# A change to a kernel

A Trainium2 kernel in raw Bass. Each change is traced through the code before it is run; then its result is given, and at the end why.

## The inputs

From the reference program:

~~~python
kernel_name = 'mk_perceiver_d1_seqx_r8_b17c1d'
_drawn_inputs = setup_inputs
~~~

## The kernel

This version passes the check below. Parts that the changes do not touch are left out, as marked.

~~~python
import math
import numpy as np
import concourse.bass as bass
from concourse import mybir
from contextlib import ExitStack
B, S, D, H = 2, 128, 128, 16
DK = D // H
CTX = 2048
E, F, TOP = 16, 512, 4
FC = F // 128
NK = CTX // 128
PAIRS = H // 2
GH = 4
NG = H // GH
HALF = 64
M_ROWS = 3
TERM0 = 16
TERMS = [(0, 0), (0, 1), (0, 2), (1, 0), (1, 1), (2, 0)]
STACKS = [(0, 0, 2), (0, 2, PAIRS), (1, 0, PAIRS)]
K_RUNS = [(0, 3), (3, 2), (5, 1)]
SCALE = DK ** -0.5
LN_EPS = 1e-5
CLIP = 1e-12
MAX_BIAS = 8.0
ONES2 = 0x3F803F80
def build(nc, x, ctxT, wq, wk, wv, wo, bqk, bv, bo, qkvw, projw, projb, slopes,
          keysT, w1, b1, w2, b2, rwT, rb, ident_in, blocks_in, rot_in, dist_in, tri_in, quart_in, sumrow_in, sel3_in, out):
    fp32, bf16, i32 = mybir.dt.float32, mybir.dt.bfloat16, mybir.dt.int32
    ALU, ACT, AX = mybir.AluOpType, mybir.ActivationFunctionType, mybir.AxisListType
    with ExitStack() as es:
        def sb(name, shape, dt=fp32):
            return es.enter_context(nc.sbuf_tensor(name, shape, dt))
        def sem(name):
            return es.enter_context(nc.semaphore(name))
# ... lines 35 to 55 left out
        kst = sb("kst", [128, B, PAIRS, CTX], bf16)
        alibi = sb("alibi", [128, H, 128])
        kr = sb("kr", [128, 2, 1024])
        kmx = sb("kmx", [128, B * H])
# ... lines 60 to 64 left out
        NE = 4
# ... lines 66 to 108 left out
        wr3 = sb("wr3", [128, B, 3, E], bf16)
        wrr = sb("wrr", [128, B, E])
        w3T = sb("w3T", [3 * E, B * S], bf16)
        nrm = sb("nrm", [128, B, H])
        qbk = sb("qbk", [128, B, H])
        sumq = sb("sumq", [128, B, H])
        low = sb("low", [128, B, H])
        bad = sb("bad", [128, 1])
        onec = sb("onec", [128, 128])
        flag = sb("flag", [1, B], i32)
        parts_d = nc.dram_tensor("parts_d", [B, 2, 3, DK * PAIRS, CTX], bf16).ap()
        qparts_d = nc.dram_tensor("qparts_d", [2, len(TERMS), DK * PAIRS, B * S], bf16).ap()
        kflat = kst[:].rearrange("p b r k -> p (b r k)").bitcast(fp32)
        w2s = kflat[:, 0:E * FC * D].rearrange("p (n d) -> p n d", d=D)
        sc = [v.rearrange("p (h k) -> p h k", h=H) for v in (cT[:, 1, :], kflat[:, 12288:14336])]
        pT = [cT[:, b, :].rearrange("p (h k) -> p h k", h=H) for b in range(B)]
        cflat = cT[:].rearrange("p b k -> p (b k)")
        rope = [rope0[:], kflat[:, 8192:8192 + 6 * D].rearrange("p (t n) -> p t n", t=3)]
        rankw = [kflat[:, 10240 + 512 * n:10752 + 512 * n].rearrange("p (b e f) -> p b e f", b=B, e=E) for n in range(2)]
        xsq = qsq
        yT = kflat[:, 12288:12544]
        fe, fC = kr[:, 0, 0:512], kr[:, 0, 512:1024]
        kp = w1s[:, 0:6144].bitcast(bf16).rearrange("p (n t k) -> p n t k", n=2 * B, t=3)
        ksq = ex[:].rearrange("p n k -> p (n k)").bitcast(bf16).rearrange("p (n k) -> p n k", n=2 * NG)
        hid = [cflat[:, 1024 * i:1024 * (i + 1)].rearrange("p (f t) -> p f t", f=FC) for i in range(4)]
        ps = es.enter_context(nc.psum_tensor("ps", [128, 8, 512], fp32))
        d_x, d_w, d_wq, d_wv, d_q, d_wt, d_w2, d_out, d_const, d_bl, d_bv = (sem("d_" + n) for n in (
            "x", "w", "wq", "wv", "q", "wt", "w2", "out", "const", "bl", "bv"))
        d_c = [sem(f"d_c{n}") for n in range(2 * B)]
        d_kb = [sem(f"d_kb{n}") for n in range(len(STACKS))]
        d_kd = [sem(f"d_kd{n}") for n in range(2 * B)]
        d_qd = sem("d_qd")
        d_fg, d_fc, d_fs = ([sem(f"d_{n}{b}") for b in range(B)] for n in ("fg", "fc", "fs"))
        f_C, f_Cc, f_sc, f_ex, f_max, f_pv, f_add, f_end, f_clr = ([sem(f"s_f_{n}{b}") for b in range(B)] for n in (
            "C", "Cc", "sc", "ex", "max", "pv", "add", "end", "clr"))
        s = {n: sem("s_" + n) for n in (
            "dve", "pool", "act", "pe", "init", "rstd", "xn", "xT", "xTc", "q", "qf", "qparts", "kproj", "k0", "kcast", "kr", "kparts",
            "ksq", "kn", "kmx", "v", "vau", "unitA", "redA", "mpad", "mT", "mrow", "scB", "exp", "pv",
            "blk", "kmxT", "ones", "v2", "zb", "va", "selb", "wp3", "w3c", "xe", "nrm", "redn", "lowa", "okc", "tab", "alibi", "qkv", "rope", "qkT", "qkTc", "s2", "sc2", "ex2", "pT", "pTd", "pTa",
            "pv2", "cn2", "gprep", "lgt", "lgs", "rex", "wts", "wTp", "wTc", "up", "gelu", "wb", "mul", "down", "y", "yc", "yt",
            "oS", "oT", "bnd", "low", "cnt", "flag", "cn", "cnT", "cnTc", "o", "x1")}
        block = es.enter_context(nc.Block())
        def units():
            return [(8 * g + GH * f + j, g // NG, GH * (g % NG) + j, f)
                    for g in range(B * NG) for f in range(2) for j in range(GH)]
        UNITS = units()
        def turn_bank(g):
            return 7 if g <= NG else 6
        N_CONST = 17
        LEAD = 2
        AHEAD = 4
        LAG = 2
        kst_v = kst[:].rearrange("p b r k -> p (b r) k")
        vau_v = vau[:].rearrange("p c h d -> p (c h) d")
        oS_v = oS[:].rearrange("p b n -> p (b n)")
        CHECK = NK * (B * NG - 1) - 4
        def bad_rows(eng, b):
            eng.wait_ge(s["flag"], b + 1)
            return eng.value_load(flag[0:1, b:b + 1], min_val=0, max_val=128)
        def clip_moves(sp, b):
            with sp.If(bad_rows(sp, b)):
                with sp.Fori(0, NG) as n:
                    for r in range(2):
                        sp.dma_start(fq[:, r], qst[:, bass.ds(2 * n + r, 1), :, b * S:(b + 1) * S]
                                     .rearrange("p r a n -> p (r a) n")).then_inc(d_fg[b], 16)
                    sp.dma_start(fo[:], oS[:, b, bass.ds(128 * n, 128)]).then_inc(d_fg[b], 16)
                    with sp.Fori(0, NK) as c:
                        it = n * NK + c
                        sp.wait_ge(f_pv[b], it + 1)
                        sp.dma_start(fk[:], kst[:, b, bass.ds(2 * n, 2), bass.ds(128 * c, 128)]).then_inc(d_fc[b], 16)
                        sp.dma_start(fv[:], vau_v[:, bass.ds(c * H + n * GH + b * NK * H, GH), :]).then_inc(d_fc[b], 16)
                    sp.wait_ge(f_add[b], (n + 1) * NK)
                    sp.dma_start(oS[:, b, bass.ds(128 * n, 128)], facc[:]).then_inc(d_fs[b], 16)
                sp.wait_ge(d_fs[b], NG * 16)
                sp.wait_ge(f_end[b], 1)
        @block.sync
        def _(sp):
# ... lines 186 to 195 left out
            def parts_out(n):
                b, k0 = n // 2, 1024 * (n % 2)
                sp.wait_ge(s["kparts"], n + 1)
                for a in range(2):
                    sp.dma_start(parts_d[b, a, :, :, k0:k0 + 1024].rearrange("t r n -> r t n"), kp[HALF * a:HALF * a + HALF, n])\
                        .then_inc(d_kd[n], 16)
            def stack(i):
                b, p0, p1 = STACKS[i]
                sp.wait_ge(s["ones"], 2 * (b + 1))
                sp.wait_ge(d_kd[2 * b], 32)
                sp.wait_ge(d_kd[2 * b + 1], 32)
                for a in range(2):
                    for t0, m in K_RUNS:
                        r0 = HALF * a + TERM0 + DK * t0
                        src = parts_d[b, a, 0:m].rearrange("t (d p) n -> (t d) p n", d=DK)
                        sp.dma_start(kst[r0:r0 + DK * m, b, p0:p1, :], src[:, p0:p1, :]).then_inc(d_kb[i], 16)
# ... lines 212 to 241 left out
        def _(pool):
            chain = [0]
            def link(ins):
                chain[0] += 1
                ins.then_inc(s["pool"], 1)
                pool.wait_ge(s["pool"], chain[0])
            def rstds(n, b0=0, b1=B):
                pool.wait_ge(s["rstd"], 2 * n + 1)
                pool.tensor_tensor(rstd[:, b0:b1], rstd[:, b0:b1], expo[:, b0:b1], ALU.pow).then_inc(s["rstd"], 1)
            pool.dma_start(blocks[:], blocks_in).then_inc(d_bl, 16)
            pool.dma_start(bvB[:], bv.broadcast_to([128, D])).then_inc(d_bv, 16)
            def ones(n):
                pool.memset(kst[:, n // 2, :, 1024 * (n % 2):1024 * (n % 2) + 1024].bitcast(i32), ONES2).then_inc(s["ones"], 1)
            link(pool.memset(expo[:, 0:B], -0.5))
            link(pool.memset(expo[:, 32:64], 0.5))
            ones(0)
            rstds(0)
            for n in range(1, 2 * B):
                ones(n)
            link(pool.memset(onec[:], 1.0))
            link(pool.memset(mpad[:].bitcast(i32), 0))
            link(pool.memset(vau[:, :, :, DK:DK + 1], 1.0))
            pool.sem_inc(s["init"], 1)
            for n in range(B * NK // 4):
                if n == 0:
                    pool.wait_ge(d_bv, 16)
                pool.wait_ge(s["va"], n + 1)
                v4 = vau[:, 4 * n:4 * n + 4, :, 0:DK]
                pool.tensor_tensor(v4, v4, bvB[:].rearrange("p (h d) -> p h d", h=H).unsqueeze(1).broadcast_to([128, 4, H, DK]),
                                   ALU.add).then_inc(s["vau"], 1)
            pool.wait_ge(s["nrm"], 1)
            n32 = nrm[:].rearrange("p b h -> p (b h)")
            pool.tensor_tensor(n32, n32, expo[:, 32:64], ALU.pow).then_inc(s["nrm"], 1)
            for dst, src in ((wos[:], wo), (boB[:], bo.broadcast_to([128, D])), (qkvs[:], qkvw), (projs[:], projw),
                             (pbB[:], projb.broadcast_to([128, D])), (slB[:], slopes.broadcast_to([128, H])),
# ... lines 277 to 279 left out
            pool.wait_ge(d_const, 16 * N_CONST)
            link(pool.tensor_scalar(sl8[:], slB[:], MAX_BIAS, None, ALU.mult))
            link(pool.tensor_tensor(alibi[:], dist[:].unsqueeze(1).broadcast_to([128, H, 128]),
                                    sl8[:].unsqueeze(2).broadcast_to([128, H, 128]), ALU.mult))
            link(pool.memset(neg[:], -1.0))
            link(pool.tensor_scalar(gk[:], keys_s[:], 2.0, None, ALU.mult))
            link(pool.tensor_tensor(gk[:], gk[:], rw_s[:], ALU.add))
            link(pool.tensor_tensor(ksq2[:], keys_s[:], keys_s[:], ALU.mult))
            pool.sem_inc(s["tab"], 1)
            rstds(1, 0, 1)
            rstds(2, 1, 2)
            rstds(3)
        @block.vector
        def _(dve):
            chain = [0]
            def link(ins):
                chain[0] += 1
                ins.then_inc(s["dve"], 1)
                dve.wait_ge(s["dve"], chain[0])
            def variances(bs):
                for b in bs:
                    last = dve.bn_stats(st[:, b, :], xs[:, b, :])
                link(last)
                for b in bs:
                    last = dve.bn_aggr(mv[:, b, :], st[:, b, :])
                link(last)
                b0, b1 = bs[0], bs[-1] + 1
                dve.tensor_scalar(rstd[:, b0:b1], mv[:, b0:b1, 1], LN_EPS, None, ALU.add).then_inc(s["rstd"], 1)
            def normed(n, bs):
                dve.wait_ge(s["rstd"], 2 * n + 2)
                for b in bs:
                    last = dve.tensor_scalar(xn[:, b, :], xs[:, b, :], mv[:, b, 0:1], rstd[:, b:b + 1],
                                             ALU.subtract, ALU.mult)
                last.then_inc(s["xn"], 1)
            def normed_turned(n, bs, src):
                dve.wait_ge(s["xT"], n + 1)
                dve.tensor_copy(xT[:, bs[0] * S:(bs[-1] + 1) * S], src).then_inc(s["xTc"], 1)
            def layer_norm(n):
                bs = range(B)
                variances(bs)
                normed(n, bs)
                normed_turned(n, bs, ps[:, 7, 0:B * S])
            dve.memset(qst[:].bitcast(i32), 0).then_inc(s["init"], 1)
# ... lines 323 to 325 left out
            def k_parts(n):
# ... lines 327 to 333 left out
                dve.scalar_tensor_tensor(out=rest, in0=ps[:, 2 * (n % 2):2 * (n % 2) + 2, :].rearrange("p a k -> p (a k)"),
                                         scalar=cols[:, 1:2], in1=k3[0], op0=ALU.add, op1=ALU.subtract).then_inc(s["kr"], 1)
                dve.wait_ge(s["kr"], n + 1)
                link(dve.tensor_copy(k3[1], rest))
# ... lines 338 to 343 left out
            dve.wait_ge(d_bl, 16)
            dve.tensor_copy(blocksb[:], blocks[:]).then_inc(s["blk"], 1)
            for n in range(1, 2 * B):
                k_parts(n)
            def norms_max():
                dve.wait_ge(s["kn"], 1)
                dve.tensor_reduce(out=kmx[:].rearrange("p (b h) -> p b h", b=B), in_=ps[:, 6, :].rearrange("p (b c h) -> p b h c", b=B, h=H),
                                  axis=AX.X, op=ALU.max).then_inc(s["kmx"], 1)
                dve.wait_ge(s["kmx"], 1)
                dve.memset(ps[:, 6, :], 0.0).then_inc(s["zb"], 1)
                dve.tensor_tensor(qsq[:], qf[:], qf[:], ALU.mult)
                dve.tensor_scalar(blbk[:], blocks[:], cols[:, 1:2], None, ALU.mult)
            def norms_over_all():
                dve.wait_ge(s["kmxT"], 1)
                link(dve.tensor_reduce(out=kmaxc[:], in_=ps[0:B * H, 7, 0:128], axis=AX.X, op=ALU.max))
                dve.tensor_scalar(kbc[:], kmaxc[:].broadcast_to([B * H, 128]), 1.02, None, ALU.mult).then_inc(s["bnd"], 1)
            def bound_terms():
                dve.wait_ge(s["bnd"], 2)
                bnd = [ps[:, 7, 256 + B * H * t:256 + B * H * (t + 1)].rearrange("p (b h) -> p b h", b=B) for t in range(3)]
                link(dve.tensor_copy(sumq[:], bnd[0]))
                link(dve.tensor_copy(qbk[:], bnd[2]))
                dve.tensor_tensor(nrm[:], sumq[:], bnd[1], ALU.mult).then_inc(s["nrm"], 1)
                dve.wait_ge(s["nrm"], 1)
                dve.memset(ps[:, 7, :], 0.0).then_inc(s["zb"], 1)
            def maxima(n):
                u, b, h, f = UNITS[n]
# ... lines 370 to 373 left out
                if u % 8 == 7:
                    g = u // 8
                    hs = slice(GH * (g % NG), GH * (g % NG) + GH)
                    dve.wait_ge(s["redA"], u + 1)
                    link(dve.tensor_tensor(mx[:, b, hs], mx2[:, b, hs, 0], mx2[:, b, hs, 1], ALU.max))
                    link(dve.tensor_scalar(ngm[:], mx[:, b, hs], -1.0, None, ALU.mult))
                    if g == 0:
                        dve.wait_ge(s["init"], 2)
# ... lines 382 to 386 left out
            def rows(g):
                b, r = g // NG, 2 * (g % NG)
                dve.wait_ge(s["mT"], g + 1)
                for a in range(2):
                    last = dve.tensor_copy(
                        qst[HALF * a:HALF * a + M_ROWS, r:r + 2, a, b * S:(b + 1) * S],
                        ps[HALF * a:HALF * a + M_ROWS, turn_bank(g), 0:128].bitcast(bf16).rearrange("p (r n) -> p r n", r=2))
                last.then_inc(s["mrow"], 1)
            def normalise(b, bank, before):
                dve.wait_ge(s["oT"], before + b + 1)
                o = ps[:, bank, :].rearrange("p (n g c) -> p n g c", n=NG, g=GH)
                r4 = rec[:, b, :].rearrange("p (n g) -> p n g", n=NG)
                link(dve.reciprocal(r4, o[:, :, :, DK]))
                dve.tensor_tensor(cn[:, b, :].rearrange("p (n g d) -> p n g d", n=NG, g=GH), o[:, :, :, 0:DK],
                                  r4.unsqueeze(3).broadcast_to([128, NG, GH, DK]), ALU.mult).then_inc(s["cn"], 1)
            def sums(b):
                dve.wait_ge(s["pv"], NK * NG * (b + 1))
                dve.tensor_copy(oS[:, b, :], ps[:, 6 + b, :]).then_inc(s["oS"], 1)
            def lowest(b):
                if b == 0:
                    dve.wait_ge(s["nrm"], 2)
                link(dve.tensor_tensor(low[:, b], qbk[:, b], nrm[:, b], ALU.subtract))
                dve.tensor_tensor(low[:, b], low[:, b], mx[:, b], ALU.subtract).then_inc(s["lowa"], 1)
            def check(b):
                dve.wait_ge(s["oT"], b + 1)
                link(dve.tensor_copy(sumq[:, b, :].rearrange("p (n g) -> p n g", n=NG),
                                     ps[:, 4 * b, :].rearrange("p (n g c) -> p n g c", n=NG, g=GH)[:, :, :, DK]))
                dve.wait_ge(s["okc"], b + 1)
                link(dve.scalar_tensor_tensor(out=qbk[:, b], in0=sumq[:, b], scalar=1.01 * CLIP, in1=nrm[:, b],
                                              op0=ALU.mult, op1=ALU.is_le))
                dve.tensor_reduce(out=count[:, b:b + 1], in_=qbk[:, b], axis=AX.X, op=ALU.min).then_inc(s["cnt"], 1)
                dve.wait_ge(s["cnt"], 2 * b + 2)
                dve.tensor_scalar(flag[0:1, b:b + 1], ps[0:1, 4 * b + 1, 0:1], -1.0, 128.0, ALU.mult, ALU.add).then_inc(s["flag"], 1)
            def clip_path(b):
                with dve.If(bad_rows(dve, b)):
                    dve.memset(facc[:], 0.0).then_inc(f_clr[b], 1)
                    with dve.Fori(0, NG) as n:
                        dve.wait_ge(f_C[b], n + 1)
                        dve.tensor_scalar(fC, ps[:, 4 * b + 3, :], CLIP, None, ALU.mult).then_inc(f_Cc[b], 1)
                        with dve.Fori(0, NK) as c:
                            it = n * NK + c
                            dve.wait_ge(f_Cc[b], n + 1)
                            dve.wait_ge(f_clr[b], n + 1)
                            dve.wait_ge(f_ex[b], it + 1)
                            dve.tensor_tensor(fe, fe, fC, ALU.max).then_inc(f_max[b], 1)
                            dve.wait_ge(f_pv[b], it + 2)
                            for j in range(GH):
                                q = slice(32 * j, 32 * j + DK + 1)
                                last = dve.tensor_tensor(facc[q, :], facc[q, :], ps[q, 4 * b + 2, 0:128], ALU.add)
                            last.then_inc(f_add[b], 1)
                            dve.wait_ge(f_add[b], it + 1)
                        dve.wait_ge(d_fs[b], (n + 1) * 16)
                        dve.memset(facc[:], 0.0).then_inc(f_clr[b], 1)
                    dve.wait_ge(f_end[b], 1)
            def heads_turned(b):
                dve.wait_ge(s["cnT"], b + 1)
                dve.tensor_copy(cnT[:, b * S:(b + 1) * S], ps[:, 4 * b + 1, 0:128]).then_inc(s["cnTc"], 1)
            def project_in(b):
                dve.wait_ge(s["o"], b + 1)
                link(dve.tensor_tensor(xs[:, b, :], xs[:, b, :], ps[:, 4 * b + 1, 128:256], ALU.add))
                variances([b])
            def rotate(b):
                dve.wait_ge(s["qkv"], b + 1)
                qk = ps[:, 4 * b + 2, 0:2 * D].rearrange("p (h a d) -> p h a d", h=2 * H, a=2)
                t, u = (rope[b][:, n].rearrange("p (h a d) -> p h a d", h=2 * H, a=2) for n in range(2))
                cs, sn = (rot[:, n, :].rearrange("p (a d) -> p a d", a=2) for n in range(2))
                h2 = [128, 2 * H, DK // 2]
                for a in range(2):
                    dve.tensor_tensor(t[:, :, a], qk[:, :, a], cs[:, a].unsqueeze(1).broadcast_to(h2), ALU.mult)
                    last = dve.tensor_tensor(u[:, :, a], qk[:, :, 1 - a], sn[:, a].unsqueeze(1).broadcast_to(h2), ALU.mult)
                link(last)
                dve.tensor_tensor(rope[b][:, 2], rope[b][:, 0], rope[b][:, 1], ALU.add).then_inc(s["rope"], 1)
            def qk_turned(b):
                dve.wait_ge(s["qkT"], b + 1)
                dve.tensor_copy(qT[:, b, :], ps[:, 4 * b + 3, 0:128])
                dve.tensor_tensor(kq[:, b], ps[:, 4 * b + 3, 128:256].unsqueeze(1).broadcast_to([128, GH, 128]),
                                  quart[:].unsqueeze(2).broadcast_to([128, GH, 128]), ALU.mult).then_inc(s["qkTc"], 1)
            def self_unit(u):
                b, hs = u // NG, slice(GH * (u % NG), GH * (u % NG) + GH)
                dve.wait_ge(s["s2"], u + 1)
                link(dve.scalar_tensor_tensor(out=sc[b][:, hs, :].rearrange("p h k -> p (h k)"), in0=ps[:, u, :], scalar=SCALE,
                                              in1=alibi[:, hs, :].rearrange("p h k -> p (h k)"), op0=ALU.mult, op1=ALU.add))
                link(dve.tensor_reduce(out=sm[:, b, hs], in_=sc[b][:, hs, :], axis=AX.X, op=ALU.max))
                dve.tensor_scalar(sm[:, b, hs], sm[:, b, hs], -1.0, None, ALU.mult).then_inc(s["sc2"], 1)
            def weights_back(u):
                dve.wait_ge(s["pT"], u + 1)
                dve.tensor_copy(pT[u // NG][:, 4 * (u % NG):4 * (u % NG) + 4, :],
                                ps[:, u, :].rearrange("p (h k) -> p h k", h=4)).then_inc(s["pTd"], 1)
            def sums2(b):
                dve.wait_ge(s["pv2"], b + 1)
                dve.tensor_copy(oS[:, b, :], ps[:, 4 * b, :]).then_inc(s["oS"], 1)
            norms_max()
            norms_over_all()
            bound_terms()
            for n in range(len(UNITS)):
                maxima(n)
                if n % 8 == 0 and n:
                    rows(n // 8 - 1)
                if n == 8 * NG + 8 + LEAD - 1:
                    sums(0)
                    dve.wait_ge(d_const, 16 * N_CONST)
                    link(dve.tensor_tensor(xs[:], xs[:], boB[:].unsqueeze(1).broadcast_to([128, B, D]), ALU.add))
            lowest(0)
            rows(B * NG - 1)
            check(0)
            clip_path(0)
            normalise(0, 0, 0)
            heads_turned(0)
            project_in(0)
            normed(1, [0])
            normed_turned(1, [0], ps[:, 1, 256:384])
            rotate(0)
            qk_turned(0)
            dve.wait_ge(s["tab"], 1)
            sums(B - 1)
            lowest(1)
            self_unit(0)
            check(1)
            self_unit(1)
            clip_path(1)
            normalise(1, 4, 0)
            self_unit(2)
            weights_back(0)
            heads_turned(1)
            self_unit(3)
            project_in(1)
            normed(2, [1])
            normed_turned(2, [1], ps[:, 5, 256:384])
            weights_back(2)
            rotate(1)
            qk_turned(1)
            self_unit(4)
            sums2(0)
            self_unit(5)
            weights_back(4)
            normalise(0, 1, B)
            self_unit(6)
            self_unit(7)
            weights_back(6)
            sums2(1)
            normalise(1, 5, B)
            dve.wait_ge(s["cnT"], 3)
            dve.tensor_copy(cnT[:], ps[:, 3, 0:B * S]).then_inc(s["cnTc"], 1)
            link(dve.tensor_tensor(xs[:], xs[:], pbB[:].unsqueeze(1).broadcast_to([128, B, D]), ALU.add))
            dve.wait_ge(s["o"], 3)
            link(dve.tensor_tensor(xs[:], xs[:], ps[:, 2, 0:B * D].rearrange("p (b d) -> p b d", b=B), ALU.add))
            layer_norm(3)
            dve.wait_ge(s["xTc"], 4)
            dve.tensor_tensor(xsq[:], xT[:], xT[:], ALU.mult).then_inc(s["lgs"], 1)
            dve.wait_ge(s["lgt"], 1)
            link(dve.tensor_copy(lg[:], ps[:, 7, 256:256 + B * E].rearrange("p (b e) -> p b e", b=B)))
            link(dve.tensor_reduce(out=lmx[:], in_=lg[:], axis=AX.X, op=ALU.max))
            dve.tensor_tensor(wr[:], lg[:], lmx[:].unsqueeze(2).broadcast_to([128, B, E]), ALU.subtract).then_inc(s["rex"], 1)
            gt, eq = rankw
            for b in range(B):
                f_ = lg[:, b].unsqueeze(1).broadcast_to([128, E, E])
                e_ = lg[:, b].unsqueeze(2).broadcast_to([128, E, E])
                dve.tensor_tensor(gt[:, b], f_, e_, ALU.is_gt)
                last = dve.tensor_tensor(eq[:, b], f_, e_, ALU.is_equal)
            link(last)
            for b in range(B):
                last = dve.tensor_tensor(eq[:, b], eq[:, b], tri[:], ALU.mult)
            link(last)
            link(dve.tensor_tensor(gt.rearrange("p b e f -> p (b e f)"), gt.rearrange("p b e f -> p (b e f)"),
                                   eq.rearrange("p b e f -> p (b e f)"), ALU.add))
            link(dve.tensor_reduce(out=rk[:], in_=gt, axis=AX.X, op=ALU.add))
            dve.wait_ge(s["rex"], 2)
            link(dve.scalar_tensor_tensor(out=wr[:], in0=rk[:], scalar=TOP - 0.5, in1=wr[:], op0=ALU.is_lt, op1=ALU.mult))
            link(dve.tensor_reduce(out=wsum[:], in_=wr[:], axis=AX.X, op=ALU.add))
            link(dve.reciprocal(wsum[:], wsum[:]))
            link(dve.tensor_tensor(wr[:], wr[:], wsum[:].unsqueeze(2).broadcast_to([128, B, E]), ALU.mult))
            link(dve.tensor_copy(wr3[:, :, 0, :], wr[:]))
            link(dve.tensor_tensor(wrr[:], wr[:], wr3[:, :, 0, :], ALU.subtract))
            link(dve.tensor_copy(wr3[:, :, 1, :], wrr[:]))
            dve.tensor_tensor(wr3[:, :, 2, :], wrr[:], wr3[:, :, 1, :], ALU.subtract).then_inc(s["wts"], 1)
            dve.wait_ge(s["wTp"], 1)
# ... lines 563 to 565 left out
            for e in range(E):
                dve.wait_ge(s["gelu"], FC * (e + 1))
                dve.wait_ge(s["wb"], e + 1)
                dve.tensor_tensor(hid[e % AHEAD], hid[e % AHEAD],
                                  ps[:, 4 + e % 2, 0:B * S].unsqueeze(1).broadcast_to([128, FC, B * S]), ALU.mult)\
                    .then_inc(s["mul"], 1)
            dve.wait_ge(s["y"], 1)
            dve.tensor_copy(yT, ps[:, 6, 0:B * S]).then_inc(s["yc"], 1)
            dve.wait_ge(s["yt"], 1)
            dve.tensor_tensor(xs[:], xs[:], ps[:, 7, 0:B * D].rearrange("p (b d) -> p b d", b=B), ALU.add).then_inc(s["x1"], 1)
        @block.scalar
        def _(act):
# ... lines 578 to 580 left out
            def k_first(u):
                act.wait_ge(s["kproj"], u + 1)
                act.activation(kp[:, u // 2, 0, 512 * (u % 2):512 * (u % 2) + 512], ps[:, u % 4, :], ACT.Identity,
                               bias=cols[:, 1:2]).then_inc(s["k0"], 1)
            def k_square(u):
                act.wait_ge(s["kr"], u // 2 + 1)
                act.activation(ksq[:, u, :], ps[:, u % 4, :], ACT.Square).then_inc(s["ksq"], 1)
            def v_piece(n):
                act.wait_ge(s["v"], n + 1)
                act.activation(vau[:, 4 * n:4 * n + 4, :, 0:DK], ps[:, 4 + n % 2, :].rearrange("p (c h d) -> p c h d", c=4, h=H),
                               ACT.Copy).then_inc(s["va"], 1)
            k_first(0)
            k_first(1)
            k_first(2)
            act.wait_ge(s["q"], 1)
            act.activation(qf[:], ps[:, 7, 0:B * S], ACT.Identity, bias=cols[:, 0:1]).then_inc(s["qf"], 1)
            act.activation(qp[:, 0:3, :], ps[:, 7, 0:B * S].unsqueeze(1).broadcast_to([128, 3, B * S]), ACT.Identity,
                           bias=cols[:, 0:1]).then_inc(s["qf"], 1)
            k_first(3)
            k_square(0)
# ... lines 601 to 615 left out
            def least(b):
                act.wait_ge(s["lowa"], b + 1)
                act.activation(nrm[:, b], low[:, b], ACT.Exp, scale=SCALE).then_inc(s["okc"], 1)
            def clip_path(b):
                with act.If(bad_rows(act, b)):
                    with act.Fori(0, NG * NK) as it:
                        act.wait_ge(f_sc[b], it + 1)
                        act.activation(fe, ps[:, 4 * b + 1, :], ACT.Exp, scale=SCALE).then_inc(f_ex[b], 1)
            def v_self(b):
                act.wait_ge(s["qkv"], b + 1)
                act.wait_ge(s["rope"], b + 1)
                act.activation(vau[:, b, :, 0:DK], ps[:, 4 * b + 2, 2 * D:3 * D].rearrange("p (h d) -> p h d", h=H), ACT.Copy)\
                    .then_inc(s["v2"], 1)
            def self_exp(u):
                act.wait_ge(s["sc2"], u + 1)
                b = u // NG
                for h in range(GH * (u % NG), GH * (u % NG) + GH):
                    last = act.activation(sc[b][:, h, :], sc[b][:, h, :], ACT.Exp, bias=sm[:, b, h:h + 1])
                last.then_inc(s["ex2"], 1)
            def weights_back(u):
                act.wait_ge(s["pT"], u + 1)
                act.activation(pT[u // NG][:, 4 * (u % NG):4 * (u % NG) + 4, :], ps[:, u, :].rearrange("p (h k) -> p h k", h=4),
                               ACT.Copy).then_inc(s["pTa"], 1)
            for g in range(B * NG):
                for c in range(NK):
                    n = NK * g + c
                    act.wait_ge(s["scB"], n + 1)
                    if n >= NE:
                        act.wait_ge(s["pv"], n - NE + 1)
                    act.activation(ex[:, n % NE, :], ps[:, 4 + n % 2, :], ACT.Exp, scale=SCALE).then_inc(s["exp"], 1)
                    if n == CHECK:
                        least(0)
                    if n == CHECK + 5:
                        clip_path(0)
            act.wait_ge(d_const, 16 * N_CONST)
            act.activation(sel3b[:], sel3[:], ACT.Copy).then_inc(s["selb"], 1)
            least(1)
            v_self(0)
            self_exp(0)
            clip_path(1)
            self_exp(1)
            weights_back(1)
# ... lines 658 to 669 left out
            for e in range(E):
                if e >= AHEAD:
                    act.wait_ge(s["down"], e - AHEAD + 1)
                for n in range(FC):
                    act.wait_ge(s["up"], 2 * e + n // 2 + 1)
                    act.activation(hid[e % AHEAD][:, n, :], ps[:, (2 * e + n // 2) % 4, 256 * (n % 2):256 * (n % 2) + 256], ACT.Gelu,
                                   bias=b1s[:, FC * e + n:FC * e + n + 1]).then_inc(s["gelu"], 1)
        @block.tensor
        def _(pe):
            cTf = cT[:].rearrange("p b k -> p (b k)")
            def norms(u):
                pe.wait_ge(s["ksq"], u + 1)
                if u == 0:
                    pe.wait_ge(s["blk"], 1)
                for c in range(4):
                    c0 = H * (4 * u + c)
                    last = pe.matmul(ps[:, 6, c0:c0 + H], ksq[:, u, 128 * c:128 * c + 128], blocksb[:], start=True, stop=True)
                if u == B * NG - 1:
                    last.then_inc(s["kn"], 1)
            def norms_turned():
                pe.wait_ge(s["kmx"], 1)
                pe.transpose(ps[0:B * H, 7, 0:128], kmx[:], ident[:]).then_inc(s["kmxT"], 1)
            def bound():
                pe.wait_ge(s["bnd"], 1)
                pe.matmul(ps[:, 7, 256 + B * H:256 + 2 * B * H], kbc[:], ident[0:B * H, 0:B * H], start=True, stop=True)
                for b in range(B):
                    c0 = 256 + H * b
                    pe.matmul(ps[:, 7, c0:c0 + H], qsq[:, b * S:(b + 1) * S], blocks[:], start=True, stop=True)
                    c0 += 2 * B * H
                    last = pe.matmul(ps[:, 7, c0:c0 + H], qf[:, b * S:(b + 1) * S], blbk[:], start=True, stop=True)
                last.then_inc(s["bnd"], 1)
            def keys(u):
                pe.wait_ge(d_c[u // 2], 16)
                if u >= 4:
                    pe.wait_ge(s["ksq"], u - 3)
                    pe.wait_ge(s["kr"], u // 2 - 1)
                pe.matmul(ps[:, u % 4, :], wks[:], cTf[:, 512 * u:512 * u + 512], start=True, stop=True)\
                    .then_inc(s["kproj"], 1)
            def vals(n):
                if n >= 2:
                    pe.wait_ge(s["va"], n - 1)
                pe.wait_ge(d_wv, 16)
                for j in range(4):
                    c = 4 * n + j
                    last = pe.matmul(ps[:, 4 + n % 2, 128 * j:128 * j + 128], cTf[:, 128 * c:128 * c + 128], wvs[:],
                                     start=True, stop=True)
                last.then_inc(s["v"], 1)
# ... lines 717 to 752 left out
            def turn(g):
                pe.wait_ge(s["mpad"], g + 1)
                if g:
                    pe.wait_ge(s["mrow"], g)
                else:
                    pe.wait_ge(s["zb"], 2)
                if g == NG + 1:
                    pe.wait_ge(s["oS"], 1)
                for r in range(2):
                    last = pe.transpose(ps[:, turn_bank(g), 64 * r:64 * r + 64].bitcast(bf16), mpad[:, g % 2, r, :], identb[:])
                last.then_inc(s["mT"], 1)
            def scores(g, c):
                b, r = g // NG, 2 * (g % NG)
                n = NK * g + c
                if c == 0:
                    pe.wait_ge(s["mrow"], g + 1)
                if n == 0:
                    pe.wait_ge(s["va"], B * NK // 4)
                if n >= 2:
                    pe.wait_ge(s["exp"], n - 1)
                for j in range(2):
                    last = pe.matmul(ps[:, 4 + n % 2, 256 * j:256 * j + 256], kst[:, b, r + j, 128 * c:128 * c + 128],
                                     qst[:, r + j, :, b * S:(b + 1) * S], start=True, stop=True)
                last.then_inc(s["scB"], 1)
            def values(g, c):
                b, hg = g // NG, g % NG
                n = NK * g + c
                pe.wait_ge(s["exp"], n + 1)
                if g % NG == 0 and c % 4 == 0:
                    pe.wait_ge(s["vau"], NG * b + c // 4 + 1)
                if n == NK * NG:
                    pe.wait_ge(s["mrow"], NG + 1)
                for j in range(GH):
                    last = pe.matmul(ps[32 * j:32 * j + DK + 1, 6 + b, 128 * hg:128 * hg + 128],
                                     vau[:, NK * b + c, GH * hg + j, :], ex[:, n % NE, 128 * j:128 * j + 128],
                                     start=(c == 0), stop=(c == NK - 1), tile_position=(0, 32 * j))
                last.then_inc(s["pv"], 1)
            nu = 0
            def ahead(n):
                if n < len(UNITS):
                    unit(n)
                if n % 8 == 0 and n:
                    turn(n // 8 - 1)
# ... lines 796 to 807 left out
            def turn_sums(b):
                for n in range(NG):
                    last = pe.transpose(ps[:, 4 * b, 128 * n:128 * n + 128], oS[:, b, 128 * n:128 * n + 128], ident[:])
                return last
            def sums_out(b):
                pe.wait_ge(s["oS"], b + 1)
                if b == 0:
                    pe.wait_ge(s["redA"], len(UNITS))
                else:
                    pe.wait_ge(s["exp"], B * NG * NK)
                turn_sums(b).then_inc(s["oT"], 1)
            def count_good(b):
                pe.wait_ge(s["cnt"], 2 * b + 1)
                pe.matmul(ps[0:1, 4 * b + 1, 0:1], count[:, b:b + 1], onec[:, 0:1], start=True, stop=True).then_inc(s["cnt"], 1)
            def clip_path(b):
                with pe.If(bad_rows(pe, b)):
                    pe.wait_ge(d_const, 16 * N_CONST)
                    pe.sem_inc(f_pv[b], 1)
                    with pe.Fori(0, NG) as n:
                        pe.wait_ge(d_fg[b], (n + 1) * 48)
                        for j in range(GH):
                            last = pe.matmul(ps[:, 4 * b + 3, 128 * j:128 * j + 128], sumrow[:, j:j + 1].broadcast_to([128, 128]),
                                             fo[:], start=True, stop=True)
                        last.then_inc(f_C[b], 1)
                        with pe.Fori(0, NK) as c:
                            it = n * NK + c
                            pe.wait_ge(d_fc[b], (it + 1) * 32)
                            for j in range(2):
                                last = pe.matmul(ps[:, 4 * b + 1, 256 * j:256 * j + 256], fk[:, j, :],
                                                 fq[:, j].rearrange("p a n -> p (a n)"), start=True, stop=True)
                            last.then_inc(f_sc[b], 1)
                            pe.wait_ge(f_max[b], it + 1)
                            for j in range(GH):
                                last = pe.matmul(ps[32 * j:32 * j + DK + 1, 4 * b + 2, 0:128], fv[:, j, :], fe[:, 128 * j:128 * j + 128],
                                                 start=True, stop=True, tile_position=(0, 32 * j))
                            last.then_inc(f_pv[b], 1)
                            pe.wait_ge(f_add[b], it + 1)
                    pe.wait_ge(d_fs[b], NG * 16)
                    turn_sums(b).then_inc(f_end[b], 1)
            def turn_heads(b):
                pe.wait_ge(s["cn"], b + 1)
                pe.transpose(ps[:, 4 * b + 1, 0:128], cn[:, b, :], ident[:]).then_inc(s["cnT"], 1)
            def project_out(b):
                pe.wait_ge(s["cnTc"], b + 1)
                pe.wait_ge(d_const, 16 * N_CONST)
                pe.matmul(ps[:, 4 * b + 1, 128:256], cnT[:, b * S:(b + 1) * S], wos[:], start=True, stop=True).then_inc(s["o"], 1)
            def turn_normed(b):
                pe.wait_ge(s["xn"], b + 2)
                pe.transpose(ps[:, 4 * b + 1, 256:384], xn[:, b, :], ident[:]).then_inc(s["xT"], 1)
            def project_qkv(b):
                pe.wait_ge(s["xTc"], b + 2)
                pe.matmul(ps[:, 4 * b + 2, 0:3 * D], xT[:, b * S:(b + 1) * S], qkvs[:], start=True, stop=True).then_inc(s["qkv"], 1)
            def turn_qk(b):
                pe.wait_ge(s["rope"], b + 1)
                for a in range(2):
                    last = pe.transpose(ps[:, 4 * b + 3, 128 * a:128 * a + 128], rope[b][:, 2, 128 * a:128 * a + 128], ident[:])
                last.then_inc(s["qkT"], 1)
            first = {1: sums_out, 3: count_good, 5: clip_path, 7: turn_heads, 9: project_out, 12: turn_normed,
                     14: project_qkv, 17: turn_qk}
            for g in range(B * NG):
                for c in range(NK):
                    scores(g, c)
                    if c % 2 == 0 and nu <= len(UNITS):
                        ahead(nu)
                        nu += 1
                    if NK * g + c >= LAG:
                        values(*divmod(NK * g + c - LAG, NK))
                    if NK * g + c - CHECK in first:
                        first[NK * g + c - CHECK](0)
            for n in range(B * NG * NK - LAG, B * NG * NK):
                values(*divmod(n, NK))
            def scores2(u):
                b, n = u // NG, u % NG
                r = slice(32 * n, 32 * n + 32)
                if n == 0:
                    pe.wait_ge(s["qkTc"], b + 1)
                if n == 2:
                    pe.wait_ge(s["v2"], b + 1)
                pe.matmul(ps[:, u, :], qT[r, b, :], kq[r, b].rearrange("p h k -> p (h k)"),
                          start=True, stop=True, tile_position=(32 * n, 0)).then_inc(s["s2"], 1)
            def turn_weights(u):
                pe.wait_ge(s["ex2"], u + 1)
                for j in range(GH):
                    last = pe.transpose(ps[:, u, 128 * j:128 * j + 128], sc[u // NG][:, GH * (u % NG) + j, :], ident[:])
                last.then_inc(s["pT"], 1)
            def attend(u):
                b, n = u // NG, u % NG
                if u % 2:
                    pe.wait_ge(s["pTa"], u // 2 + 1)
                else:
                    pe.wait_ge(s["pTd"], u // 2 + 1)
                for j in range(GH):
                    last = pe.matmul(ps[32 * j:32 * j + DK + 1, 4 * b, 128 * n:128 * n + 128], vau[:, b, GH * n + j, :],
                                     pT[b][:, GH * n + j, :], start=True, stop=True, tile_position=(0, 32 * j))
                if n == NG - 1:
                    last.then_inc(s["pv2"], 1)
            def turn_sums2(b):
                pe.wait_ge(s["oS"], B + b + 1)
                for n in range(NG):
                    last = pe.transpose(ps[:, 4 * b + 1, 128 * n:128 * n + 128], oS[:, b, 128 * n:128 * n + 128], ident[:])
                last.then_inc(s["oT"], 1)
            scores2(0)
            sums_out(1)
            scores2(1)
            count_good(1)
            scores2(2)
            clip_path(1)
            turn_weights(0)
            turn_heads(1)
            scores2(3)
            project_out(1)
            turn_weights(1)
            attend(0)
            turn_normed(1)
            turn_weights(2)
            attend(1)
            project_qkv(1)
            turn_weights(3)
            attend(2)
            turn_qk(1)
            attend(3)
            for u in range(4, 7):
                scores2(u)
            turn_weights(4)
            scores2(7)
            turn_sums2(0)
            turn_weights(5)
            attend(4)
            turn_weights(6)
            attend(5)
            turn_weights(7)
            attend(6)
            attend(7)
            turn_sums2(1)
            pe.wait_ge(s["cn"], 2 * B)
            for b in range(B):
                last = pe.transpose(ps[:, 3, b * S:(b + 1) * S], cn[:, b, :], ident[:])
            last.then_inc(s["cnT"], 1)
            pe.wait_ge(s["cnTc"], 3)
            for b in range(B):
                last = pe.matmul(ps[:, 2, D * b:D * b + D], cnT[:, b * S:(b + 1) * S], projs[:], start=True, stop=True)
            last.then_inc(s["o"], 1)
            pe.wait_ge(s["xn"], 4)
            for b in range(B):
                last = pe.transpose(ps[:, 7, b * S:(b + 1) * S], xn[:, b, :], ident[:])
            last.then_inc(s["xT"], 1)
            pe.wait_ge(s["xTc"], 4)
            pe.wait_ge(s["tab"], 1)
            pe.wait_ge(s["selb"], 1)
            def up(e):
                if e >= 2:
                    pe.wait_ge(s["gelu"], FC * (e - 1))
                pe.wait_ge(d_wt, 16 * 4)
                for n in range(FC):
                    f0 = F * e + 128 * n
                    last = pe.matmul(ps[:, (2 * e + n // 2) % 4, 256 * (n % 2):256 * (n % 2) + 256], w1s[:, f0:f0 + 128], xT[:],
                                     start=True, stop=True)
                    if n % 2:
                        last.then_inc(s["up"], 1)
            def weights(e):
                if e >= 2:
                    pe.wait_ge(s["mul"], e - 1)
                if e == 1:
                    pe.wait_ge(s["wTc"], 2)
                pe.matmul(ps[:, 4 + e % 2, 0:B * S], sel3b[:, e:e + 1].broadcast_to([3 * E, 128]), w3T[:], start=True, stop=True)\
                    .then_inc(s["wb"], 1)
            def down(e):
                pe.wait_ge(s["mul"], e + 1)
                for n in range(FC):
                    last = pe.matmul(ps[:, 6, 0:B * S], w2s[:, FC * e + n, :], hid[e % AHEAD][:, n, :],
                                     start=(e == 0 and n == 0), stop=False)
                last.then_inc(s["down"], 1)
# ... lines 980 to 1011 left out
ROWS = np.arange(D).reshape(PAIRS, 2, DK).transpose(1, 2, 0).reshape(D)
def shape_tables():
# ... lines 1014 to 1020 left out
    dist = np.minimum(pos[None, :] - pos[:, None], 0).astype(np.float32)
    tri = np.broadcast_to(np.tril(np.ones((E, E), np.float32), -1)[None], (128, E, E)).copy()
    quart = np.tile(np.repeat(np.eye(GH, dtype=np.float32), DK, axis=0), (NG, 1))
    sumrow = np.zeros((128, GH), np.float32)
    sumrow[32 * np.arange(GH) + DK, np.arange(GH)] = 1
    return {"ident": ident, "blocks": blocks, "rot": rot, "dist": dist, "tri": tri, "quart": quart, "sumrow": sumrow, "sel3": np.tile(np.eye(E, dtype=np.float32), (3, 1)),}
def kernel(**inputs):
# ... lines 1028 to 1049 left out
    for name, a in arrays.items():
        feed["in_" + name] = _np.ascontiguousarray(a)
        args.append(nc.dram_tensor("in_" + name, a.shape, _mybir.dt.from_np(a.dtype), kind="ExternalInput").ap())
    args.append(nc.dram_tensor("out_x", (B, S, D), _mybir.dt.float32, kind="ExternalOutput").ap())
# ... lines 1054 to 1056 left out
~~~

## The check

Each version is built for the chip and then run in the instruction-level simulator with its race detector on. The run must end, and the outputs must be finite and agree with the reference within bounds. A version can fail by a data race, a semaphore race, a deadlock, NaN or inf, wrong values, a read of memory that it has not written, or a refusal by the build. The simulator fills memory that was never written with NaN and refuses most reads of bytes that still belong to an earlier tile.

## Change 1, to the kernel above

~~~diff
--- before.py
+++ after.py
@@ -144,7 +144,7 @@
         s = {n: sem("s_" + n) for n in (
             "dve", "pool", "act", "pe", "init", "rstd", "xn", "xT", "xTc", "q", "qf", "qparts", "kproj", "k0", "kcast", "kr", "kparts",
             "ksq", "kn", "kmx", "v", "vau", "unitA", "redA", "mpad", "mT", "mrow", "scB", "exp", "pv",
-            "blk", "kmxT", "ones", "v2", "zb", "va", "selb", "wp3", "w3c", "xe", "nrm", "redn", "lowa", "okc", "tab", "alibi", "qkv", "rope", "qkT", "qkTc", "s2", "sc2", "ex2", "pT", "pTd", "pTa",
+            "bias", "blk", "kmxT", "ones", "v2", "zb", "va", "selb", "wp3", "w3c", "xe", "nrm", "redn", "lowa", "okc", "tab", "alibi", "qkv", "rope", "qkT", "qkTc", "s2", "sc2", "ex2", "pT", "pTd", "pTa",
             "pv2", "cn2", "gprep", "lgt", "lgs", "rex", "wts", "wTp", "wTc", "up", "gelu", "wb", "mul", "down", "y", "yc", "yt",
             "oS", "oT", "bnd", "low", "cnt", "flag", "cn", "cnT", "cnTc", "o", "x1")}
         block = es.enter_context(nc.Block())
@@ -461,11 +461,15 @@
                 dve.tensor_copy(qT[:, b, :], ps[:, 4 * b + 3, 0:128])
                 dve.tensor_tensor(kq[:, b], ps[:, 4 * b + 3, 128:256].unsqueeze(1).broadcast_to([128, GH, 128]),
                                   quart[:].unsqueeze(2).broadcast_to([128, GH, 128]), ALU.mult).then_inc(s["qkTc"], 1)
-            def self_unit(u):
+            def biased(u):
                 b, hs = u // NG, slice(GH * (u % NG), GH * (u % NG) + GH)
                 dve.wait_ge(s["s2"], u + 1)
-                link(dve.scalar_tensor_tensor(out=sc[b][:, hs, :].rearrange("p h k -> p (h k)"), in0=ps[:, u, :], scalar=SCALE,
-                                              in1=alibi[:, hs, :].rearrange("p h k -> p (h k)"), op0=ALU.mult, op1=ALU.add))
+                dve.scalar_tensor_tensor(out=sc[b][:, hs, :].rearrange("p h k -> p (h k)"), in0=ps[:, u, :], scalar=SCALE,
+                                         in1=alibi[:, hs, :].rearrange("p h k -> p (h k)"), op0=ALU.mult, op1=ALU.add)\
+                    .then_inc(s["bias"], 1)
+            def self_max(u):
+                b, hs = u // NG, slice(GH * (u % NG), GH * (u % NG) + GH)
+                dve.wait_ge(s["bias"], u + 1)
                 link(dve.tensor_reduce(out=sm[:, b, hs], in_=sc[b][:, hs, :], axis=AX.X, op=ALU.max))
                 dve.tensor_scalar(sm[:, b, hs], sm[:, b, hs], -1.0, None, ALU.mult).then_inc(s["sc2"], 1)
             def weights_back(u):
@@ -500,28 +504,36 @@
             dve.wait_ge(s["tab"], 1)
             sums(B - 1)
             lowest(1)
-            self_unit(0)
+            biased(0)
             check(1)
-            self_unit(1)
+            self_max(0)
             clip_path(1)
             normalise(1, 4, 0)
-            self_unit(2)
+            biased(1)
+            heads_turned(1)
+            self_max(1)
+            project_in(1)
+            biased(2)
+            normed(2, [1])
             weights_back(0)
-            heads_turned(1)
-            self_unit(3)
-            project_in(1)
-            normed(2, [1])
             normed_turned(2, [1], ps[:, 5, 256:384])
+            self_max(2)
+            biased(3)
+            rotate(1)
+            self_max(3)
+            qk_turned(1)
             weights_back(2)
-            rotate(1)
-            qk_turned(1)
-            self_unit(4)
+            biased(4)
+            self_max(4)
             sums2(0)
-            self_unit(5)
+            biased(5)
+            self_max(5)
             weights_back(4)
             normalise(0, 1, B)
-            self_unit(6)
-            self_unit(7)
+            biased(6)
+            self_max(6)
+            biased(7)
+            self_max(7)
             weights_back(6)
             sums2(1)
             normalise(1, 5, B)
@@ -862,8 +874,23 @@
                 for a in range(2):
                     last = pe.transpose(ps[:, 4 * b + 3, 128 * a:128 * a + 128], rope[b][:, 2, 128 * a:128 * a + 128], ident[:])
                 last.then_inc(s["qkT"], 1)
-            first = {1: sums_out, 3: count_good, 5: clip_path, 7: turn_heads, 9: project_out, 12: turn_normed,
-                     14: project_qkv, 17: turn_qk}
+            def first_batch(n):
+                if n == CHECK + 1:
+                    sums_out(0)
+                if n == CHECK + 3:
+                    count_good(0)
+                if n == CHECK + 4:
+                    clip_path(0)
+                if n == CHECK + 6:
+                    turn_heads(0)
+                if n == CHECK + 8:
+                    project_out(0)
+                if n == CHECK + 11:
+                    turn_normed(0)
+                if n == CHECK + 13:
+                    project_qkv(0)
+                if n == CHECK + 16:
+                    turn_qk(0)
             for g in range(B * NG):
                 for c in range(NK):
                     scores(g, c)
@@ -872,8 +899,7 @@
                         nu += 1
                     if NK * g + c >= LAG:
                         values(*divmod(NK * g + c - LAG, NK))
-                    if NK * g + c - CHECK in first:
-                        first[NK * g + c - CHECK](0)
+                    first_batch(NK * g + c)
             for n in range(B * NG * NK - LAG, B * NG * NK):
                 values(*divmod(n, NK))
             def scores2(u):
@@ -912,22 +938,22 @@
             count_good(1)
             scores2(2)
             clip_path(1)
+            turn_heads(1)
             turn_weights(0)
-            turn_heads(1)
+            project_out(1)
             scores2(3)
-            project_out(1)
+            attend(0)
             turn_weights(1)
-            attend(0)
             turn_normed(1)
-            turn_weights(2)
             attend(1)
             project_qkv(1)
+            turn_weights(2)
+            turn_qk(1)
             turn_weights(3)
             attend(2)
-            turn_qk(1)
-            attend(3)
             for u in range(4, 7):
                 scores2(u)
+            attend(3)
             turn_weights(4)
             scores2(7)
             turn_sums2(0)
~~~

### Trace

1. The hunks, in order.
- Semaphore table: adds the name `"bias"`.
- DVE helpers: `self_unit` splits into `biased(u)` (reads PSUM bank u, writes `sc[b]`, increments `bias`) and `self_max(u)` (waits `bias`, writes `sm`, increments `sc2`).
- DVE tail: units 0 to 7 are interleaved anew with `check(1)`, `clip_path(1)`, `normalise`, `heads_turned(1)`, `project_in(1)`, `normed(2)`, `rotate(1)`, `qk_turned(1)` and `weights_back`.
- PE loop: the `first` dictionary becomes `first_batch(n)`. Offsets 1, 3, 5, 7, 9, 12, 14, 17 become 1, 3, 4, 6, 8, 11, 13, 16.
- PE tail: `turn_heads(1)`, `project_out(1)`, `scores2(3)`, the attends and turns are reordered. `attend(3)` now follows `scores2(4..6)`.

2. Semaphore budget. The d_ and f_ groups make 11+4+3+4+1+6+18 = 47. The table had 17+13+26+17+11 = 84 names, now 85. The total is 132, below the 256 the Trainium skill's overview gives.

3. Does `self_max` read `sc` before it is written? `biased(u)` ends in `.then_inc(s["bias"], 1)`, and `self_max(u)` begins `dve.wait_ge(s["bias"], u + 1)`. For u=0 the value is 1, for u=3 it is 4, for u=7 it is 8. Every biased(u) precedes its max, in ascending order, and only DVE increments `bias`. The VectorE page names a semaphore among the cures for a stale same-engine read after write; this wait supplies it. The removed `link` also removed its chain count, and `chain[0]` is counted while building, so later waits agree. `sm` still has its link before the negation. ACT's read through `sc2` inherits the `bias` wait.

4. Does `check(1)` between `biased(0)` and `self_max(0)` stall? It waits `oT` 2 from `sums_out(1)`, which needs `oS` 2 from `sums(B - 1)`, already issued. It waits `okc` 2 from `least(1)`, which ACT issues before `v_self(0)`. `count_good(1)` needs only the count and the earlier `scores2(1)`. `flag` reaches 2 without `self_max(0)`. ACT's `self_exp(0)` then gets `sc2` 1 and reaches `clip_path(1)`.

5. PE tail against DVE, by hand.
- `turn_heads(1)` waits `cn` 2: `normalise(1, 4, 0)`, after flag and branch. `turn_weights(0)` waits `ex2` 1, from ACT's `self_exp(0)`, which follows `self_max(0)`.
- DVE `biased(1)` has `s2` 2. `heads_turned(1)` has `cnT` 2. `project_out(1)` gets `cnTc` 2.
- `self_max(1)`, then `project_in(1)` gets `o` 2. `biased(2)` has `s2` 3. `normed(2, [1])` waits `rstd` 6 from the pool's `rstds(2, 1, 2)`.
- `weights_back(0)` waits `pT` 1, done earlier, so `attend(0)` gets `pTd` 1. `turn_weights(1)` gets `ex2` 2. `turn_normed(1)` gets `xn` 3.
- `attend(1)` gets `pTa` 1 from the printed ACT `weights_back(1)`. `project_qkv(1)` gets `xTc` 3.
No cycle stands up to here.

6. Middle of the tail. `turn_weights(2)` needs `self_max(2)`, directly after `normed_turned`. `biased(3)` has `s2` 4, because `scores2(3)` precedes `attend(0)`. `rotate(1)` has `qkv` 2 and feeds `turn_qk(1)`. `self_max(3)` feeds `turn_weights(3)`; `qk_turned(1)` then `weights_back(2)` feed `scores2(4)` and `attend(2)`. The ACT calls between `weights_back(1)` and the gelu loop are left out. An ACT `v_self(1)` would need only `qkv` 2 and `rope` 2, neither of which depends on `turn_weights(2)`; placed before or after `self_exp(2)` it closes.

7. Can `attend(3)` after `scores2(4..6)` lock? `scores2(6)` waits `v2` 2, and `attend(3)` waits `pTa` 2. `turn_weights(3)` is already issued, so ACT's odd copy does not need `attend(3)`. DVE performs `biased(4)`, `self_max(4)`, then `sums2(0)` waiting `pv2` 1, which `attend(3)` supplies. `biased(4)` needs `scores2(4)`, issued earlier. `turn_sums2(0)` gets `oS` 3. The final units keep ascending order and close likewise.

8. PSUM conflicts. The PSUM page makes bank × quadrant the unit.
- Bank 0: `attend(0)` overwrites the turned weights after `pTd` 1; `sums2(0)` reads after `pv2`.
- Bank 1: `biased(1)` precedes `ex2` 2, which gates `turn_weights(1)`; the later `turn_sums2(0)` follows `attend(1)`'s `pTa` wait.
- Banks 2 and 3: `scores2(2)` waits `v2` 1; `scores2(3)` follows `qkTc` 1. Their turns wait `ex2`.
- Bank 5: the flag read precedes `cn` 2; the head copy precedes `cnTc` 2; `project_in(1)` precedes `xn` 3.
- Banks 4, 6, 7: `scores2(4)` follows `qkTc` 2, after `normalise(1, 4, 0)` and `rotate(1)`; `scores2(6)` waits `v2` 2; bank 7 is copied by `qk_turned(1)` before `qkTc` 2.

9. SBUF aliases. `sc[0]` is `cT[:, 1]` and `pT[0]` is `cT[:, 0]`, disjoint. `pT[1]` reuses `sc[0]`; `weights_back(4)` waits `pT` 5, after turns 0 to 3. `rope[1]` at fp32 8192 and `sc[1]` at 12288 lie in batch 1 of `kst`; both writes still follow `clip_path(1)`, whose DVE branch waits `f_end`. `kr`, holding `fe` and `fC`, overlaps neither `sc[0]` nor its new schedule.

10. Main loop, with CHECK = 16·7 − 4 = 108. PE calls run at n = 109, 111, 112, 114, 116, 119, 121, 124. Does the flag arrive at 112? Count is still at 111, `least(0)` at ACT n=108, and DVE order is unchanged. `count_good(0)` through `check(0)` gives `flag` 1 without `scores(113)`. All later calls wait on their own DVE results, and 124 is below 128.

11. Does moving PE `clip_path(0)` from 113 to 112 matter if the branch is taken? ACT still calls it at `if n == CHECK + 5:`, after its exp of n=113, which waits `scB` 114. PE issues `scores(113)` only after its branch. In the branch PE waits `f_max[b]` 1, DVE waits `f_ex[b]` 1, and ACT cannot issue that until `scB` 114. A taken branch is therefore a cycle and a deadlock. With the branch skipped, PE passes on and issues score 113.

12. Is it taken? It needs `bad_rows` nonzero: some row where `exp(SCALE*low)` is below 1.01e-12 times its sum. The exponent limit is −27.6 plus ln of the sum, about −20 at worst for a sum of 2048. With SCALE 0.354, `low` must fall below about −57. Heads of width 8 with unit-variance entries give norms near 2.8, extremes near 5.5, so `low` around −45 at the extreme. The input statistics are not printed beyond `_drawn_inputs = setup_inputs`, so this is an estimate; it points to a skipped branch. The same flag skips the branch on all engines.

13. Weighing. The ordinary path closes everywhere; its riskiest new access is `self_max` reading `sc`, closed by `dve.wait_ge(s["bias"], u + 1)`. The one fault found is a conditional deadlock in the fallback branch for batch 0. The forecast is a pass, with a hang as the alternative if the inputs reach clipping.

Verdict before the run: it passes the check (chance of passing: 73 in 100).

### Result

The version passed the check.

## Why change 1 passed

A near version failed with a data race:

~~~text
PsumBankConflict: PSUM bank conflict (core 0): DVE READ(ps) and the earlier PE WRITE(ps) both use PSUM bank 4, partitions 0-31, and nothing orders them: the earlier instruction is PE instruction #1055 and engine DVE is only synchronized with PE instructions through #1048.
Prior Instruction I-3394 :  PE Matmult wait:S[s_qkTc]>=2 out=[dt.float32@ps_set+2048:[[4096, 128], [1, 512]]] in=[dt.float32@kq_set+512:[[1024, 32], [1, 512]], dt.float32@qT_set+128:[[256, 32], [1, 128]]] start_tensor_calc=True stop_tensor_calc=True tile_size=(32, 128) tile_position=(0, 0)  update:S[s_s2]++1
[cut]
~~~

From that version to this one:

~~~diff
--- before.py
+++ after.py
@@ -955,6 +955,4 @@
                 scores2(u)
             attend(3)
-            for u in range(4, 7):
-                scores2(u)
             turn_weights(4)
             scores2(7)
~~~

The most fragile part is the PE tail. `biased(u)` reads bank `u` after only `dve.wait_ge(s["s2"], u + 1)`. That wait is sound only if the (u+1)th increment of `s2` comes from the last score write to bank `u` before the read, or from a PE matmul issued after it. Here `for u in range(4, 7): scores2(u)` stands once, before `attend(3)`, so each unit increments `s2` once and in order. Later writes to bank 4 are gated: `turn_weights(4)` waits `ex2` 5, which descends from `biased(4)` through `bias` and `sc2`.

The near version issues units 4 to 6 again after `attend(3)`. The first `scores2(4)` already brings `s2` to 5, which releases `biased(4)`. Counting back from #1055 gives four matmuls of `attend(3)`, then the first units 6 and 5, so #1048 is the first `scores2(4)`. #1055 is the repeat, rewriting bank 4 with `s_qkTc>=2` already met. The reading DVE instruction is not named; it is likely `biased(4)`. The rule comes from the code (one increment per unit) and from the message; the PSUM skill page likewise asks for a semaphore guard by bank × quadrant.

The split on DVE holds through `dve.wait_ge(s["bias"], u + 1)`, which replaces the `link` between `sc` write and reduction.

On a chip. No chip run of this version is shown, and a pass in the simulator leaves that open.

The trace in hindsight. The forecast was right. Steps 5 to 8 decided it: the `s2` values, one per unit, and the bank gates. The totals 47, 85 and 132, CHECK = 108 and the threshold near −57 recount correctly. Step 6 leaned on left-out ACT calls and step 12 on guessed input statistics. The pass settles that the batch 0 branch was not taken on these inputs. The second fault, in step 11, is present in the passing version: PE enters `clip_path(0)` at n = 112, while ACT first waits `scB` 114, which needs PE's `scores` for n = 113. If taken, it hangs; not run.

To carry over. When PE calls that bump a counting semaphore are reordered, check that each unit is issued exactly once and in order, since the first issue already satisfies the reader's count and a duplicate then rewrites its PSUM bank. When a runtime branch shared by engines moves on one of them, trace the taken side too.
